# A change to a kernel

A Trainium2 kernel in Tile. Each change is traced through the code before it is run; then its result is given, and at the end why.

## The inputs

From the reference program:

~~~python
kernel_name = 'mk_gps_d1_gnn_r16_1fc262'
~~~

The reference program's inputs, by name, type and shape:

~~~text
x: float32 [3125, 256]
src: int32 [100000]
dst: int32 [100000]
L0_gnn_theta_w: float32 [256, 256]
L0_gnn_theta_b: float32 [256]
L0_gnn_phi_w: float32 [256, 256]
L0_gnn_phi_b: float32 [256]
L0_mix_w_qkv: float32 [1536, 256]
L0_mix_w_out: float32 [256, 512]
L0_mix_b_out: float32 [256]
L0_ffn_Wr: float32 [256, 8]
L0_ffn_br: float32 [8]
L0_ffn_ln_g: float32 [8, 256]
L0_ffn_ln_b: float32 [8, 256]
L0_ffn_W1: float32 [8, 256, 1024]
L0_ffn_b1: float32 [8, 1024]
L0_ffn_W2: float32 [8, 1024, 256]
L0_ffn_b2: float32 [8, 256]
~~~

## The kernel

This version passes the check below. Parts that the changes do not touch are left out, as marked.

~~~python
from contextlib import ExitStack
import concourse.bass as bass
import concourse.tile as tile
from concourse import mybir
from concourse._compat import with_exitstack
from concourse.masks import make_identity
F32 = mybir.dt.float32
BF16 = mybir.dt.bfloat16
I32 = mybir.dt.int32
I16 = mybir.dt.int16
U32 = mybir.dt.uint32
AF = mybir.ActivationFunctionType
OP = mybir.AluOpType
AX = mybir.AxisListType
PSUM = bass.MemoryType.PSUM
DRAM = bass.MemoryType.DRAM
P = 128
N = 3125
NT = 25
NP = NT * P
TAIL = N - (NT - 1) * P
D = 256
NE = 100000
T = 782
EP = P * T
HEADS, DH = 8, 64
INNER = HEADS * DH
E = 8
H = 1024
FC = H // P
SM = 4 + FC
EPS = 1e-5
NEG = -1.0e38
GROUPS = ((12, 25), (6, 12), (1, 6), (0, 1))
STEPS = (240, 161, 228, 153)
CAPS = (512, 256, 256)
G = len(GROUPS)
COL = [sum(STEPS[:g]) for g in range(G + 1)]
W = 8
WN = 5
LAG, STORED, PER_MIX = 6, 4, 6
PER_TILE = (5, 7, 4)
TICK = 1.25
ROWS = 256
KEYS = 391
KR = EP // KEYS
DUMP = NP
MAGIC = 1597463007.0
@with_exitstack
def gps_layer(ctx: ExitStack, tc: tile.TileContext, x, src, dst, thetaT, phiT, gbias, wq, wkvT,
              woT, bout, wr, br, small, w12, b2, out):
    nc = tc.nc
    keep = ctx.enter_context(tc.tile_pool(name="keep", bufs=1))
    dram = ctx.enter_context(tc.tile_pool(name="dram", bufs=1, space=DRAM))
    clock = {"now": 0.0, "edges": 0, "tasks": 0, "pe": 0.0}
    def on_pe(us):
        clock["pe"] = max(clock["pe"], clock["now"]) + us / TICK
    def row_index(ap):
        return bass.IndirectOffsetOnAxis(ap=ap, axis=0)
    issued = []
    ahead = []
    def behind(now):
        for a in now:
            for b in ahead:
                tc.add_manual_dep(a.ins, b.ins.name, mybir.DependencyInfo(
                    mybir.DependencyClass.NoSync, mybir.DependencyReason.DATA), reason="issue order")
        ahead[:] = now
        issued.extend(now)
    moved = []
    def move(queue, to, of):
        now = queue.dma_start(to, of)
        if moved:
            tc.add_manual_dep(now.ins, moved[-1].ins.name, mybir.DependencyInfo(
                mybir.DependencyClass.NoSync, mybir.DependencyReason.DATA), reason="issue order")
        moved[:] = [now]
    def gather(to, table, index):
        got = nc.gpsimd.indirect_dma_start(out=to, out_offset=None, in_=table, in_offset=row_index(index))
        behind([got])
    def scatter(*rows):
        put = []
        for table, index, of in rows:
            put.append(nc.gpsimd.indirect_dma_start(out=table, out_offset=row_index(index), in_=of, in_offset=None))
            for b in put[:-1]:
                tc.declare_no_dep(put[-1].ins, b.ins, reason="distinct rows")
        behind(put)
    b_d = dram.tile([NP, D], F32, name="b_d")
    s_d = dram.tile([EP + 1, D], F32, name="s_d")
    xs_d = [dram.tile([E * cap + 2 * P * (GROUPS[g][1] - GROUPS[g][0]), D], F32, name=f"xs_d{g}")
            for g, cap in enumerate(CAPS)]
    ys_d = [dram.tile([E * cap + 1, D], F32, name=f"ys_d{g}") for g, cap in enumerate(CAPS)]
    ident = keep.tile([P, P], F32, name="ident")
    make_identity(nc, ident)
    win = ExitStack()
    wide = win.enter_context(tc.tile_pool(name="win", bufs=WN))
    mm = win.enter_context(tc.tile_pool(name="mm", bufs=2, space=PSUM))
    early = ExitStack()
    ea = early.enter_context(tc.tile_pool(name="early", bufs=1))
    apart = keep.tile([P, P], F32, name="apart")
    nc.gpsimd.iota(apart, pattern=[[1, P]], base=0, channel_multiplier=-1, allow_small_or_imprecise_dtypes=True)
    before = keep.tile([P, P], F32, name="before")
    nc.vector.tensor_scalar(before, apart, 0.0, None, op0=OP.is_gt)
    def to_next(pool, apart):
        one_more = pool.tile([P, P], F32, name="one_more")
        nc.vector.tensor_scalar(one_more, apart, -1.0, None, op0=OP.is_equal)
        wraps = pool.tile([P, P], F32, name="wraps")
        nc.vector.tensor_scalar(wraps, apart, float(P - 1), None, op0=OP.is_equal)
        return one_more, wraps
    following = to_next(ea, apart)
    one_less = ea.tile([P, P], F32, name="one_less")
    nc.vector.tensor_scalar(one_less, apart, 1.0, None, op0=OP.is_equal)
    wraps_b = ea.tile([P, P], F32, name="wraps_b")
    nc.vector.tensor_scalar(wraps_b, apart, float(1 - P), None, op0=OP.is_equal)
    ones = keep.tile([P, P], F32, name="ones")
    nc.vector.memset(ones, 1.0)
    count = keep.tile([P, E], F32, name="count")
    nc.gpsimd.iota(count, pattern=[[1, E]], base=0, channel_multiplier=0, allow_small_or_imprecise_dtypes=True)
    one_h = keep.tile([P, 1], BF16, name="one_h")
    nc.vector.memset(one_h, 1.0)
    node = keep.tile([P, NT], F32, name="node")
    nc.gpsimd.iota(node, pattern=[[P, NT]], base=0, channel_multiplier=1, allow_small_or_imprecise_dtypes=True)
    lane = node[:, 0:1]
    eps = keep.tile([P, 1], F32, name="eps")
    nc.vector.memset(eps, EPS)
    real = keep.tile([P, 1], F32, name="real")
    nc.vector.tensor_scalar(real, lane, float(TAIL), None, op0=OP.is_lt)
    dstI = ea.tile([P, T], I32, name="dstI")
    srcI = keep.tile([P, T], I32, name="srcI")
    cut = keep.tile([P, T], F32, name="cut")
    x_sb = keep.tile([P, NT, D], F32, name="x_sb")
    SPLIT = GROUPS[0][0]
    xn_lo = keep.tile([P, SPLIT, D], F32, name="xn_lo")
    xn_hi = keep.tile([P, NT - SPLIT, D], F32, name="xn_hi")
    def xn2(i):
        return xn_lo[:, i, :] if i < SPLIT else xn_hi[:, i - SPLIT, :]
    def xnT(i, c=None):
        rows = xn2(i).rearrange("p (c k) -> p c k", c=2)
        return rows if c is None else rows[:, c, :]
    end_i = keep.tile([P, NT], I32, name="end_i")
    to_node = keep.tile([P, G, NT], F32, name="to_node")
    through = keep.tile([P, G, P], BF16, name="through")
    am_w = keep.tile([P, 2, 2 * D], F32, name="am_w")
    bias = keep.tile([1, 2 * D], F32, name="bias")
    wr_sb = keep.tile([P, 2, E], F32, name="wr_sb")
    br_sb = keep.tile([1, E], F32, name="br_sb")
    b2_sb = keep.tile([E, D], F32, name="b2_sb")
    sm = keep.tile([P, SM, E], F32, name="sm")
    table = keep.tile([P, 1], F32, name="table")
    bad = keep.tile([P, 2 * G - 1], F32, name="bad")
    share = keep.tile([P, 2, NT], F32, name="share")
    slot_i = keep.tile([P, 2, NT], I32, name="slot_i")
    from_i = keep.tile([P, 2, NT], I32, name="from_i")
    full = keep.tile([P, E], F32, name="full")
    nc.vector.memset(bad, 0.0)
    def rows_of(of, g):
        return of[P * COL[g]:P * COL[g + 1]].rearrange("(p t) -> p t", t=STEPS[g])
    x_rows = x[0:(NT - 1) * P].rearrange("(i p) d -> p i d", p=P)
    def load_x():
        nc.vector.memset(x_sb[:, NT - 1, :], 0.0)
        for i0 in range(0, NT - 1, 6):
            move(nc.sync, x_sb[:, i0:i0 + 6, :], x_rows[:, i0:i0 + 6, :])
        move(nc.sync, x_sb[0:TAIL, NT - 1, :], x[(NT - 1) * P:N])
    def moments(pool, of, n):
        st = pool.tile([P, nc.vector.BN_STATS_DIM], F32, name=f"st{n}")
        nc.vector.bn_stats(st, of)
        mv = pool.tile([P, nc.vector.BN_AGGR_DIM], F32, name=f"mv{n}")
        nc.vector.bn_aggr(mv, st)
        return mv[:, 0:1], mv[:, 1:2]
    def normalize(to, of, mean, rs):
        nc.vector.tensor_scalar(to, of, mean, rs, op0=OP.subtract, op1=OP.mult)
    def norm_stages(work, ps, i, wb=None, b_rows=None, held=None):
        mean, var = moments(work, x_sb[:, i, :], 0)
        rs = work.tile([P, 1], F32, name="rs")
# ... lines 173 to 175 left out
        xn = work.tile([P, D], F32, name="xn")
        normalize(xn, x_sb[:, i, :], mean, rs)
        tr = ps.tile([P, 2, P], F32, name="tr")
# ... lines 179 to 183 left out
        if wb is not None:
            bp = ps.tile([P, D], F32, name="bp")
# ... lines 186 to 188 left out
            if i % 5 == 0:
                held["bt"] = work.tile([P, 5, D], F32, name="bt", bufs=2)
            nc.scalar.copy(held["bt"][:, i % 5, :], bp)
            if i % 5 == 4:
                move(nc.sync, b_rows[:, i - 4:i + 1, :], held["bt"])
    def skewed(pieces, stages, also):
        pieces = list(pieces)
        for k in range(len(pieces) + max(ago for _, ago in stages)):
            for stage, ago in stages:
                if 0 <= k - ago < len(pieces):
                    next(pieces[k - ago], None)
            if k in also:
                also[k]()
    def search(pool, work, ps, flat):
        table = flat.rearrange("(r t) -> r t", t=KEYS)
        ends = work.tile([P, 2], I32, name="ends")
        with nc.allow_non_contiguous_dma(reason="one edge of each run"):
            for k in range(2):
                move(nc.sync, ends[:, k:k + 1], table[k * P:(k + 1) * P, KEYS - 1:KEYS])
        ends_f = work.tile([P, 2], F32, name="ends_f")
        nc.vector.tensor_copy(ends_f, ends)
        row = work.tile([P, NP], I16, name="row")
        nc.gpsimd.iota(row, pattern=[[1, NP]], base=0, channel_multiplier=0)
        past_p = ps.tile([P, NT, 2], F32, name="past_p")
        for k in range(2):
            past = work.tile([P, NP], BF16, name="past")
# ... lines 215 to 217 left out
        run = pool.tile([P, NT], F32, name="run")
        nc.vector.tensor_reduce(run, past_p, AX.X, OP.add)
        keys = {}
        def fetch():
            run_i = pool.tile([P, NT], I32, name="run_i")
            nc.vector.tensor_copy(run_i, run)
            for i in reversed(range(NT)):
                keys[i] = pool.tile([P, KEYS], I32, name=f"keys{i}")
                gather(keys[i], table, run_i[:, i:i + 1])
        return run, keys, fetch
    def places(pool, ps, run, keys, bound, following):
        upto = pool.tile([P, NT + 1], F32, name="upto")
        nc.vector.memset(upto[:, NT:NT + 1], 0.0)
        for i in reversed(range(NT)):
            hit = pool.tile([P, KEYS], BF16, name="hit", bufs=2)
# ... lines 233 to 236 left out
        next_p = ps.tile([P, NT], F32, name="mm")
# ... lines 238 to 240 left out
        has = pool.tile([P, NT], F32, name="has")
# ... lines 242 to 245 left out
    def borders(pool, ps, firsts, lasts, ok, following):
        n = len(firsts)
        fl = pool.tile([P, 2, n + 1], F32, name="fl")
        for g in range(n):
# ... lines 250 to 253 left out
        next_p = ps.tile([P, n], F32, name="mm")
# ... lines 255 to 257 left out
        to = pool.tile([P, n], F32, name="to")
        nc.vector.tensor_tensor(to, fl[:, 1, 0:n], next_p, OP.not_equal)
        nc.vector.tensor_scalar(to, to, ok, None, op0=OP.mult)
        valid = pool.tile([P, n], F32, name="valid")
        nc.vector.tensor_scalar(valid, fl[:, 1, 0:n], 0.0, None, op0=OP.is_ge)
        nc.vector.tensor_tensor(to, to, valid, OP.mult)
        dump = pool.tile([P, 1], F32, name="dump")
# ... lines 265 to 270 left out
        new = pool.tile([P, P], F32, name="new")
        rows = pool.tile([P, 2, P], F32, name="rows")
        for g in range(n):
            rows_p = ps.tile([P, 2, P], F32, name="mm")
# ... lines 275 to 277 left out
            if g == 0:
                nc.vector.memset(new[:, 0:1], 1.0)
            else:
                nc.vector.tensor_tensor(new[:, 0:1], rows_p[:, 0, 0:1], rows[:, 1, P - 1:P], OP.not_equal)
            rows = pool.tile([P, 2, P], F32, name="rows")
# ... lines 283 to 287 left out
    def cuts(dstI, lo, hi):
        nc.vector.tensor_tensor(cut[:, lo + 1:hi], dstI[:, lo + 1:hi], dstI[:, lo:hi - 1], OP.not_equal)
        nc.vector.tensor_scalar(cut[:, lo + 1:hi], cut[:, lo + 1:hi], NEG, None, op0=OP.mult)
    def fold(g, j, t, last):
        if last is not None:
            nc.vector.scalar_tensor_tensor(g[:, j, :], last, cut[:, t:t + 1], g[:, j, :], op0=OP.add, op1=OP.max)
        return g[:, j, :]
    def carry(pool, ps, g, last, chain, carried):
        lt_p = ps.tile([P, 2, P], F32, name="mm")
# ... lines 297 to 300 left out
        st = pool.tile([P, 2, P], F32, name="ct", bufs=2)
        for c in range(2):
            nc.vector.tensor_tensor_scan(st[:, c, :], through[:, g, :], lt_p[:, c, :],
                                         chain[0][:, c, P - 1:P] if chain else 0.0, op0=OP.add, op1=OP.max)
        chain[:] = [st]
        yield 2
        cr_p = ps.tile([P, D], F32, name="mm")
# ... lines 308 to 311 left out
        cr = pool.tile([P, D + 1], F32, name=f"cr{g}", bufs=1)
# ... lines 313 to 315 left out
    def last_rows(work, i, table):
        r1 = work.tile([P, D], F32, name="r1", bufs=4)
        gather(r1, table, end_i[:, i:i + 1])
        return r1
    def without_edges(ps, i):
        am = ps.tile([P, 2 * D], F32, name="mm")
        nc.tensor.matmul(am, ones[0:1, :], bias, start=True, stop=False)
        for c in range(2):
            nc.tensor.matmul(am, xnT(i, c), am_w[:, c, :], start=False, stop=False)
        nc.tensor.matmul(am[:, D:2 * D], ident, x_sb[:, i, :], start=False, stop=True)
        on_pe(3.1)
        yield 3
        nc.scalar.copy(xn2(i), am[:, 0:D])
        nc.scalar.copy(x_sb[:, i, :], am[:, D:2 * D])
    def roots(work, v):
        y = work.tile([P, 2], F32, name="root")
        nc.vector.tensor_scalar(y.bitcast(I32), v.bitcast(I32), -0.5, MAGIC, op0=OP.mult, op1=OP.add)
        nc.vector.tensor_scalar(v, v, -0.5, None, op0=OP.mult)
        for _ in range(3):
            t = work.tile([P, 2], F32, name="root_t")
            nc.vector.tensor_mul(t, y, y)
            nc.vector.tensor_mul(t, t, v)
            nc.vector.scalar_tensor_tensor(y, t, 1.5, y, op0=OP.add, op1=OP.mult)
        return y
    def token_tile(work, ps, i, r1, slices, carried, top, top_i, newton=False, then=None):
        xi = x_sb[:, i, :]
        at_once = then is not None
        def after(ticks):
            return min(ticks, 1) if at_once else ticks
        picks = []
        for g in slices:
            picks.append(work.tile([P, P], F32, name="oh", bufs=G))
            nc.vector.tensor_scalar(picks[-1], apart, to_node[:, g, i:i + 1], None, op0=OP.is_equal)
        yield after(3)
        while slices[-1] not in carried:
            yield 1
        r2 = ps.tile([P, D + 1], F32, name="am")
        for k, g in enumerate(slices):
            nc.tensor.matmul(r2, picks[k], carried[g], start=(k == 0), stop=(k == len(slices) - 1))
        on_pe(0.65 * len(slices))
        yield after(3)
        none = work.tile([P, 1], F32, name="none")
# ... lines 358 to 364 left out
        rs = work.tile([P, 2], F32, name="rs1")
# ... lines 366 to 368 left out
        if newton:
            rs = roots(work, rs)
            yield 1
        else:
            nc.scalar.activation(rs, rs, AF.Sqrt)
            yield after(4)
            nc.vector.reciprocal(rs, rs)
        off = work.tile([P, 1], F32, name="off")
        nc.vector.scalar_tensor_tensor(off, mean, -1.0, rs[:, 0:1], op0=OP.mult, op1=OP.mult)
        xt = work.tile([P, D], F32, name="xt")
        nc.scalar.activation(xt, xi, AF.Identity, bias=off, scale=rs[:, 0:1])
        if then:
            nc.scalar.activation(table, eps, AF.Gelu)
            both = work.tile([P, 1], F32, name="both")
            nc.vector.tensor_mul(both, rs[:, 0:1], rs[:, 1:2])
            normalize(xn2(i), xi, mean, both)
            then()
        else:
            nc.scalar.activation(xn2(i), xt, AF.Copy, scale=rs[:, 1:2])
        yield after(3)
        tr = ps.tile([P, 2, P], F32, name="mm")
# ... lines 390 to 393 left out
        xtT = work.tile([P, 2, P], F32, name="xtT", bufs=1)
        nc.scalar.copy(xtT, tr)
        yield after(2)
        lg = ps.tile([P, E], F32, name="mm")
        nc.tensor.matmul(lg, ones[0:1, :], br_sb, start=True, stop=False)
        for c in range(2):
            nc.tensor.matmul(lg, xtT[:, c, :], wr_sb[:, c, :], start=False, stop=(c == 1))
        on_pe(0.5)
        yield after(4)
        nc.vector.max(top, lg)
        nc.vector.max_index(top_i, top, lg)
    def shares(ro, i0, i1, top, top_i, made):
        nt = i1 - i0
        s0, s1 = share[:, 0, i0:i1], share[:, 1, i0:i1]
        nc.vector.tensor_sub(s1, top[:, :, 0], top[:, :, 1])
        nc.scalar.activation(s1, s1, AF.Tanh, scale=0.5)
        which = ro.tile([P, nt, 2], F32, name="which")
        nc.vector.tensor_copy(which, top_i[:, :, 0:2])
        pick = ro.tile([P, 2, nt, E], F32, name="pick")
        for k in range(2):
            nc.vector.tensor_tensor(pick[:, k], which[:, :, k:k + 1].to_broadcast([P, nt, E]),
                                    count[:, None, :].to_broadcast([P, nt, E]), OP.is_equal)
        made.append(pick)
        yield 3
        nc.vector.tensor_scalar(s0, s1, 0.5, 0.5, op0=OP.mult, op1=OP.add)
        nc.vector.tensor_scalar(s1, s1, -0.5, 0.5, op0=OP.mult, op1=OP.add)
    def slots(ro, ps, g, half, i0, i1, pick, taken):
        first, cap = GROUPS[g][0], CAPS[g]
        of_group = (GROUPS[g][1] - first) * P
        nt = i1 - i0
        took = ro.tile([P, nt, E], F32, name="took")
        nc.vector.tensor_add(took, pick[:, 0], pick[:, 1])
        if i1 == NT:
            nc.vector.tensor_scalar(took[:, nt - 1, :], took[:, nt - 1, :], real, None, op0=OP.mult)
        cnt_p = ps.tile([P, 2, nt, E], F32, name="mm")
        nc.tensor.matmul(cnt_p[:, 0], before, took, start=True, stop=True)
        nc.tensor.matmul(cnt_p[:, 1], ones, took, start=True, stop=True)
        goes_on = ro.tile([P, E, nt], F32, name="goes_on")
        nc.vector.memset(goes_on, 1.0)
        nc.vector.memset(goes_on[:, :, 0:1], 0.0)
        yield 3
        tot = ro.tile([P, E, nt], F32, name="tot")
        nc.vector.tensor_copy(tot, cnt_p[:, 1].rearrange("p i e -> p e i"))
        upto = ro.tile([P, E, nt], F32, name="upto_e")
        if taken:
            nc.vector.tensor_copy(upto[:, :, 0], tot[:, :, 0])
            nc.vector.tensor_add(tot[:, :, 0], tot[:, :, 0], taken[-1])
        all_in = ro.tile([P, E, nt], F32, name=f"all_in{half}")
        nc.vector.tensor_tensor_scan(all_in.rearrange("p e i -> p (e i)"), goes_on.rearrange("p e i -> p (e i)"),
                                     tot.rearrange("p e i -> p (e i)"), 0.0, op0=OP.mult, op1=OP.add)
        if taken:
            nc.vector.tensor_copy(tot[:, :, 0], upto[:, :, 0])
        taken.append(all_in[:, :, nt - 1])
        nc.vector.tensor_sub(upto, all_in, tot)
        rank = ro.tile([P, nt, E], F32, name="rank")
        nc.vector.tensor_tensor(rank, cnt_p[:, 0], upto.rearrange("p e i -> p i e"), OP.add)
        over = ro.tile([P, nt, E], F32, name="over")
        nc.vector.tensor_scalar(over, rank, float(cap), None, op0=OP.is_ge)
        lost = ro.tile([P, nt, E], F32, name="lost")
        nc.vector.tensor_tensor(lost, over, took, OP.mult)
        nc.vector.tensor_reduce(bad[:, 1 + 2 * g + half:2 + 2 * g + half], lost.rearrange("p i e -> p (i e)"), AX.X, OP.add)
        yield 1
        base = ro.tile([P, E], F32, name="base")
        nc.vector.tensor_scalar(base, count, float(cap), None, op0=OP.mult)
        nc.vector.tensor_tensor(rank, rank, base[:, None, :].to_broadcast([P, nt, E]), OP.add)
        dump = ro.tile([P, nt], F32, name="dump2")
        nc.vector.tensor_scalar(dump, node[:, i0:i1], float(E * cap - first * P), None, op0=OP.add)
        away = ro.tile([P, nt, E], F32, name="away")
        nc.vector.tensor_tensor(away, dump[:, :, None].to_broadcast([P, nt, E]), rank, OP.subtract)
        nc.vector.tensor_tensor(away, away, over, OP.mult)
        nc.vector.tensor_tensor(rank, rank, away, OP.add)
        yield 1
        mine = ro.tile([P, 2, nt, E], F32, name="mine")
        nc.vector.tensor_tensor(mine, pick, rank[:, None, :, :].to_broadcast([P, 2, nt, E]), OP.mult)
        slot_f = ro.tile([P, 2, nt], F32, name="slot_f")
        nc.vector.tensor_reduce(slot_f, mine, AX.X, OP.add)
        nc.vector.tensor_scalar(from_i[:, :, i0:i1], slot_f, float(E * cap), None, op0=OP.min)
        out2 = ro.tile([P, nt], F32, name="out2")
        nc.vector.tensor_scalar(out2, slot_f[:, 1, :], float(E * cap), float(of_group), op0=OP.is_ge, op1=OP.mult)
        nc.vector.tensor_tensor(slot_f[:, 1, :], slot_f[:, 1, :], out2, OP.add)
        nc.vector.tensor_copy(slot_i[:, :, i0:i1], slot_f)
    def rows_in(i):
        return P if i < NT - 1 else TAIL
    HALF = FC * D
    def first_of(w):
        return w.rearrange("p (c f k) -> p c f k", c=2, f=FC)
    def second_of(w):
        return w.rearrange("p (f d) -> p f d", f=FC)
    def load_w(pool, e, queue):
        w = pool.tile([P, 2 * HALF], F32, name="w")
        move(queue, w, w12[e])
        return first_of(w[:, 0:HALF]), second_of(w[:, HALF:2 * HALF])
    class Units:
        def __init__(self, ps, act, n, whole=False):
            self.ps, self.act, self.n, self.behind, self.whole = ps, act, n, None, whole
        def run(self, e, w1t, xe, w2t, done, between):
            n = self.n
            hT = []
            for f in range(FC):
                hp = self.ps.tile([P, ROWS], F32, name="hp")
                for c in range(2):
                    nc.tensor.matmul(hp[:, 0:n], w1t[:, c, f, :], xe[:, c, 0:n], start=(c == 0), stop=(c == 1))
                hT.append(self.act.tile([P, ROWS], F32, name="hT", bufs=14))
                nc.scalar.activation(hT[f][:, 0:n], hp[:, 0:n], AF.Gelu, bias=sm[:, 4 + f, e:e + 1])
                on_pe(n / P * 0.43)
                self.second(f)
                if f in between:
                    between[f]()
                yield
            self.second(FC)
            self.behind = [hT, w2t, done, {}]
        def second(self, f):
            if self.behind is None:
                return
            hT, w2t, done, yp = self.behind
            ns = self.n // P
            per = FC * ns // FC
            if f and f * per % FC == 0:
                done(f * per // FC - 1, yp[f * per // FC - 1])
            if f == FC:
                return
            for k in range(f * per, (f + 1) * per):
                r, q = k // FC, k % FC
                if q == 0:
                    yp[r] = self.ps.tile([P, D], F32, name="yp")
                nc.tensor.matmul(yp[r], hT[q][:, r * P:(r + 1) * P], w2t[:, q, :], start=(q == 0),
                                 stop=(q == FC - 1 and self.whole))
            on_pe(per * 0.43)
        def last(self):
            for f in range(FC + 1):
                self.second(f)
                yield
    def room(least=0.25):
        return max(least, clock["pe"] - clock["now"] - 2)
    class Stream:
        def __init__(self, wts, act, ps):
            self.wts, self.act, self.ps = wts, act, ps
            self.lots, self.through, self.open = [], set(), True
            self.held = {}
        def add(self, g):
            self.lots += [(g, e, h) for e in range(E) for h in range(CAPS[g] // ROWS)]
        def two(self, what, v):
            g, e, h = self.lots[2 * v]
            one = CAPS[g] == 2 * ROWS
            rows = what[g][e * CAPS[g]:e * CAPS[g] + 2 * ROWS]
            return rows.rearrange("(k p s) d -> p k s d", p=P, k=1 if one else 2)
        def at(self, to):
            return xn_hi[:, 4 * to:4 * to + 4, :]
        def as_two(self, rows, v):
            return rows.rearrange("p (k s) d -> p k s d", k=1 if CAPS[self.lots[2 * v][0]] == 2 * ROWS else 2)
        def rows(self, v):
            if 2 * v < len(self.lots) and ("xs", v) not in self.held:
                xs = self.held["xs", v] = self.at(v % 2)
                move(nc.scalar, self.as_two(xs, v), self.two(xs_d, v))
        def turn(self, u):
            if ("xs", u // 2) in self.held and ("tr", u) not in self.held:
                tr = self.held["tr", u] = self.ps.tile([P, 2, ROWS], F32, name="trf", bufs=1)
                for c in range(2):
                    for r in range(ROWS // P):
                        nc.tensor.transpose(tr[:, c, r * P:(r + 1) * P],
                                            self.held["xs", u // 2][:, u % 2 * 2 + r, c * P:(c + 1) * P], ident)
                on_pe(ROWS / P * 0.6)
        def scaled(self, u):
            if ("tr", u) in self.held and ("xe", u) not in self.held:
                e = self.lots[u][1]
                xe = self.held["xe", u] = self.act.tile([P, 2, ROWS], F32, name="xe")
                for c in range(2):
                    nc.scalar.activation(xe[:, c, :], self.held["tr", u][:, c, :], AF.Identity,
                                         bias=sm[:, 2 + c, e:e + 1], scale=sm[:, c, e:e + 1])
        def next_w(self, q):
            self.held["w", q] = load_w(self.wts, q % E, nc.scalar)
        def go(self):
            units = Units(self.ps, self.act, ROWS)
            u, q = 0, -1
            for k in range(3):
                self.next_w(k)
            while True:
                if u == len(self.lots):
                    for _ in units.last():
                        yield room()
                    units.behind = None
                    if not self.open:
                        break
                    while u == len(self.lots):
                        yield 1
                if ("xe", u) not in self.held:
                    self.rows(u // 2)
                    yield 8
                    self.turn(u)
                    yield 2
                    self.scaled(u)
                    yield 2
                g, e, h = self.lots[u]
                v = u // 2
                if u % 2 == 0:
                    ys = self.at(2) if v % 2 else self.act.tile([P, 4, D], F32, name="ys", bufs=1)
                def done(r, yp, u=u, ys=ys):
                    g, e, h = self.lots[u]
                    nc.tensor.matmul(yp, ident[0:E, e:e + 1].to_broadcast([E, P]), b2_sb, start=False, stop=True)
                    nc.scalar.copy(ys[:, u % 2 * 2 + r, :], yp)
                    if u % 2 and r:
                        move(nc.scalar, self.two(ys_d, u // 2), self.as_two(ys, u // 2))
                        if u + 1 == len(self.lots) or self.lots[u + 1][0] != g:
                            self.through.add(g)
                between = {4: lambda: self.turn(u + 1), 6: lambda: self.scaled(u + 1)}
                if u % 2 == 0:
                    between[1] = lambda: self.rows(v + 1)
                if h == 0:
                    q += 1
                    if q:
                        between[7] = lambda: self.next_w(q + 2)
                w1t, w2t = self.held["w", q]
                for _ in units.run(e, w1t, self.held["xe", u], w2t, done, between):
                    yield room()
                u += 1
            self.next_w(q + 3)
            for e in range(3):
                dense_w[e] = self.held["w", q + 1 + e]
            nc.scalar.activation(table, eps, AF.Sqrt)
            dense_half(3, 1, xn_hi[:, 0:FC, :].rearrange("p i d -> p (i d)"))
    def spread(pool, i, pick):
        by = pool.tile([P, 2, E], F32, name="by", bufs=1)
        for k in range(2):
            nc.vector.tensor_scalar(by[:, k, :], pick[:, k, 0, :], share[:, k, i:i + 1], None, op0=OP.mult)
        nc.vector.tensor_add(full, by[:, 0, :], by[:, 1, :])
    def dense_tile(act, ps, mm, i, shared, w, next_w):
        tr = mm.tile([P, 2, P], F32, name="mm")
        for c in range(2):
            nc.tensor.transpose(tr[:, c, :], xn2(i)[:, c * P:(c + 1) * P], ident)
        xT = act.tile([P, 2, P], F32, name="xT", bufs=1)
        nc.vector.tensor_copy(xT, tr)
        held = {}
        yield 1
        def scaled(e):
            if e < E:
                held["xe", e] = act.tile([P, 2, ROWS], F32, name="xe")
                for c in range(2):
                    nc.vector.tensor_scalar(held["xe", e][:, c, 0:P], xT[:, c, :], sm[:, c, e:e + 1],
                                            sm[:, 2 + c, e:e + 1], op0=OP.mult, op1=OP.add)
        scaled(0)
        o = act.tile([P, D], F32, name="o", bufs=1)
        def second_bias():
            bt_p = mm.tile([E, P], F32, name="mm")
            nc.tensor.transpose(bt_p, full, ident)
            bt = act.tile([E, P], F32, name="bt", bufs=1)
            nc.vector.tensor_copy(bt, bt_p)
            held["bt"] = bt
        def add_bias():
            bb = mm.tile([P, D], F32, name="mm")
            nc.tensor.matmul(bb, held["bt"], b2_sb, start=True, stop=True)
            nc.vector.tensor_add(x_sb[:, i, :], x_sb[:, i, :], bb)
        units = Units(ps, act, P, True)
        for e in range(E):
            def done(r, yp, e=e):
                if e == 0:
                    nc.vector.tensor_scalar(o, yp, full[:, 0:1], None, op0=OP.mult)
                else:
                    nc.vector.scalar_tensor_tensor(o, yp, full[:, e:e + 1], o, op0=OP.mult, op1=OP.add)
            between = {1: lambda e=e: scaled(e + 1)}
            if e == 1:
                between.update({3: second_bias, 5: add_bias})
            if e:
                between[7] = lambda e=e: next_w(e - 1)
            while e == 1 and not shared:
                yield 1
            for _ in units.run(e, w[e][0], held["xe", e], w[e][1], done, between):
                yield 1
        nc.vector.tensor_add(o, o, x_sb[:, i, :])
        for _ in units.last():
            yield 1
        n = rows_in(i)
        move(nc.sync, out[i * P:i * P + n, :], o[0:n])
    def all_of(steps):
        for _ in steps:
            pass
    ET = mybir.EngineType
    by_hand = ExitStack()
    by_hand.enter_context(tc.manual_schedule(engines={ET.PE, ET.DVE, ET.Activation, ET.SP}))
    first = ExitStack()
    work = first.enter_context(tc.tile_pool(name="first", bufs=3))
    once = first.enter_context(tc.tile_pool(name="once", bufs=1))
    ps1 = first.enter_context(tc.tile_pool(name="first_p", bufs=2, space=PSUM))
    ps0 = first.enter_context(tc.tile_pool(name="past_p", bufs=1, space=PSUM))
    wb = once.tile([P, 2, D], F32, name="wb")
    move(nc.scalar, am_w[:, :, 0:D], thetaT.rearrange("(c p) o -> p c o", p=P))
    move(nc.scalar, wb, phiT.rearrange("(c p) o -> p c o", p=P))
    run, keys, run_keys = search(ea, once, ps0, dst)
    load_x()
    nc.vector.tensor_sub(wb, wb, am_w[:, :, 0:D])
    for g in range(G):
        move(nc.sync, srcI[:, COL[g]:COL[g + 1]], rows_of(src, g))
        move(nc.sync, dstI[:, COL[g]:COL[g + 1]], rows_of(dst, g))
    b_rows = b_d.rearrange("(i p) d -> p i d", p=P)
    b_held = {}
    skewed((norm_stages(work, ps1, i, wb, b_rows, b_held) for i in range(NT)), ((4, 5), (3, 4), (2, 3), (1, 2), (0, 0)), {8: run_keys})
    first.close()
    ea = early.enter_context(tc.tile_pool(name="early2", bufs=1))
    wkv = ea.tile([P, 2, 2 * INNER], F32, name="wkv")
    move(nc.scalar, wkv, wkvT.rearrange("(c p) e -> p c e", p=P))
    mixp = early.enter_context(tc.tile_pool(name="mix", bufs=2))
    p1 = early.enter_context(tc.tile_pool(name="p1", bufs=1, space=PSUM))
    p2 = early.enter_context(tc.tile_pool(name="p2", bufs=2, space=PSUM))
    wq_sb = ea.tile([P, INNER // P, D], F32, name="wq_sb")
    wo_sb = ea.tile([P, INNER // P, D], F32, name="wo_sb")
    ok = ea.tile([P, 1], F32, name="ok")
    cuts(dstI, 0, STEPS[0])
    def loads():
        am_b = ea.tile([1, 3 * D], F32, name="am_b")
        move(nc.scalar, am_b[:, 0:D], bout)
        move(nc.scalar, am_b[:, D:3 * D], gbias)
        move(nc.scalar, wr_sb, wr.rearrange("(c p) e -> p c e", p=P))
        move(nc.scalar, br_sb, br)
        move(nc.scalar, b2_sb, b2)
        move(nc.scalar, sm, small)
        low = ea.tile([1, D], F32, name="low")
        nc.vector.memset(low, NEG)
        zero = ea.tile([P, 1, D], F32, name="zero")
# ... lines 711 to 713 left out
        nc.vector.tensor_copy(bias[:, D:2 * D], am_b[:, 0:D])
        move(nc.scalar, wq_sb, wq.rearrange("(r p) d -> p r d", p=P))
        move(nc.scalar, wo_sb, woT.rearrange("(r p) o -> p r o", p=P))
        yield 10
        move(nc.scalar, s_d[0:1, :], low)
        for g, cap in enumerate(CAPS):
            move(nc.scalar, ys_d[g][E * cap:E * cap + 1, :], zero[0:1, 0, :])
            fill = xs_d[g][0:E * cap].rearrange("(e p t) d -> e p t d", p=P, e=E)
            for e in range(E):
                yield 6
                move(nc.scalar, fill[e], zero.to_broadcast([P, cap // P, D]))
    def order():
        for g in range(1, G):
            cuts(dstI, COL[g], COL[g + 1])
            yield 1
        fl = ea.tile([P, 2, G + 1], F32, name="fl")
# ... lines 730 to 734 left out
        prev_p = mm.tile([P, G], F32, name="mm")
        nc.tensor.matmul(prev_p, one_less, fl[:, 1, 1:G + 1], start=True, stop=False)
        nc.tensor.matmul(prev_p, wraps_b, fl[:, 1, 0:G], start=False, stop=True)
        rises = ea.tile([P, T - 1], BF16, name="rises")
# ... lines 739 to 742 left out
        flag = ea.tile([P, 2 * G], F32, name="flag")
# ... lines 744 to 748 left out
        rise = ea.tile([P, 1], F32, name="rise")
# ... lines 750 to 752 left out
        all_p = mm.tile([P, 1], F32, name="mm")
# ... lines 754 to 762 left out
    dots_p = p1.tile([P, 4, P], F32, name="dots_p")
    def mixer_weights():
        wm = ea.tile([P, 2 * 2 * HEADS], F32, name="wm")
        wkv_h = wkv.rearrange("p c (h e) -> p (c h) e", e=DH)
        nc.vector.tensor_reduce(wm, wkv_h, AX.X, OP.add)
        nc.vector.tensor_scalar(wm, wm, 1.0 / DH, None, op0=OP.mult)
        nc.vector.tensor_tensor(wkv_h, wkv_h, wm[:, :, None].to_broadcast([P, 4 * HEADS, DH]), OP.subtract)
    def mixer(i):
        kv = p2.tile([P, 2, INNER], F32, name="kv")
# ... lines 772 to 776 left out
        sq = mixp.tile([P, 2 * HEADS, DH], F32, name="sq")
        nc.scalar.activation(sq, kv.rearrange("p k (h e) -> p (k h) e", e=DH), AF.Square)
        vn = mixp.tile([P, INNER], F32, name="vn")
        nc.scalar.copy(vn, kv[:, 1, :])
        yield 3
        var = mixp.tile([P, 2 * HEADS], F32, name="var")
        nc.vector.tensor_reduce(var, sq, AX.X, OP.add)
        yield 2
        rs = mixp.tile([P, 2 * HEADS], F32, name="rsk")
# ... lines 786 to 788 left out
        both = mixp.tile([P, HEADS], F32, name="both")
        nc.vector.tensor_mul(both, rs[:, 0:HEADS], rs[:, HEADS:2 * HEADS])
        kn = mixp.tile([P, HEADS, DH], F32, name="kn")
# ... lines 792 to 795 left out
        for r in range(4):
            nc.tensor.matmul(dots_p[:, r, :], vn[:, r * P:(r + 1) * P], knf[:, r * P:(r + 1) * P],
                             start=(i == 0 and r == 0), stop=(i == NT - 1), skip_group_check=True)
    def mixer_product():
        yield 6
        dt = ea.tile([P, 4, P], F32, name="dt")
# ... lines 802 to 806 left out
        gs = ea.tile([P, 4, D], F32, name="gs")
        for r in range(4):
            gp = mm.tile([P, D], F32, name="mm")
# ... lines 810 to 812 left out
        for c in range(2):
            mp = mm.tile([P, D], F32, name="mm")
# ... lines 815 to 819 left out
    def start(task, at=None):
        clock["tasks"] += 1
        tasks.append([clock["now"] if at is None else at, clock["tasks"], task])
    def tick():
        while True:
            due = [t for t in tasks if t[0] <= clock["now"]]
            if not due:
                return
            one = min(due)
            before_it = len(issued)
            wait = next(one[2], None)
            if wait is None:
                tasks.remove(one)
            else:
                one[0] += wait
            clock["now"] += len(issued) - before_it
    late = ExitStack()
    at_hand = {}
    chain = []
    def open_late():
        early.close()
        for name, n in (("tok", 2), ("route", 1), ("wts", 3), ("act", 2)):
            at_hand[name] = late.enter_context(tc.tile_pool(name=name, bufs=n))
        at_hand["ffp"] = late.enter_context(tc.tile_pool(name="ffp", bufs=2, space=PSUM))
        at_hand["amp"] = late.enter_context(tc.tile_pool(name="amp", bufs=1, space=PSUM))
        at_hand["ffn"] = Stream(at_hand["wts"], at_hand["act"], at_hand["ffp"])
        start(at_hand["ffn"].go())
    class Both:
        def tile(self, shape, dt, name):
            return (at_hand["amp"] if name == "am" else mm).tile(shape, dt, name=name)
# ... lines 850 to 852 left out
    def routed_tile(i, *args, **also):
        yield from token_tile(at_hand["tok"], both_ps, i, *args, **also)
        routed.add(i)
    def dispatch(g, half, i0, i1, top, top_i, taken):
        ro = at_hand["route"]
        while not all(i in routed for i in range(i0, i1)) or len(taken) < half:
            yield 1
        yield 1
        made = []
        at = i0 - GROUPS[g][0]
        rest = shares(ro, i0, i1, top[:, at:at + i1 - i0, :], top_i[:, at:at + i1 - i0, :], made)
        start(rest, clock["now"] + next(rest))
        yield from slots(ro, mm, g, half, i0, i1, made[0], taken)
        yield 3 if g == G - 2 else 6
        put = []
        for i in range(i0, i1):
            n = rows_in(i)
            for k in range(2):
                put.append((xs_d[g][:], slot_i[0:n, k, i:i + 1], xn2(i)[0:n]))
        scatter(*put)
    def group(g):
        i0, i1 = GROUPS[g]
        ro = at_hand["route"]
        top = ro.tile([P, i1 - i0, E], F32, name="top")
        top_i = ro.tile([P, i1 - i0, E], U32, name="top_i")
        rows = s_d[0:1 + P * COL[g + 1], :]
        slices = range(g + 1)
        while g == G - 1 and g - 1 not in at_hand["ffn"].through:
            yield 0.5
        start(carry(at_hand["tok"], mm, g, clock["last"], chain, carried))
        yield STORED if g < G - 1 else STORED - 1
        if g == G - 1:
            shared = []
            dense = dense_tile(at_hand["act"], at_hand["ffp"], mm, 0, shared, dense_w, next_dense)
            start(routed_tile(0, last_rows(at_hand["tok"], 0, rows), slices, carried, top[:, 0, :], top_i[:, 0, :],
                              then=lambda: start(dense)))
            while 0 not in routed:
                yield 1
            made = []
            yield from shares(ro, 0, 1, top, top_i, made)
            spread(at_hand["act"], 0, made[0])
            shared.append(True)
            return
        taken = []
        half = (i0 + i1 + 1) // 2
        waiting = [dispatch(g, 0, i0, half, top, top_i, taken), dispatch(g, 1, half, i1, top, top_i, taken)]
# ... lines 899 to 904 left out
        if g == 0:
            start(rest_without_edges())
        while any(t[2] is one for t in tasks for one in waiting):
            yield 1
        yield 5
# ... lines 910 to 915 left out
    odd = keep.tile([1, 1], I32, name="odd")
    def verdict():
        sum_p = mm.tile([1, 2 * G - 1], F32, name="mm")
        nc.tensor.matmul(sum_p, ones[:, 0:1], bad, start=True, stop=True)
        yield 4
        odd_f = keep.tile([1, 1], F32, name="odd_f")
        nc.vector.tensor_reduce(odd_f, sum_p, AX.X, OP.add)
        nc.vector.tensor_copy(odd, odd_f)
    def rest_without_edges():
        for i in (*range(6, 12), *range(1, 6), 0):
            start(without_edges(mm, i))
            yield 4
    dense_w = {}
    def dense_half(e, k, to):
        move(nc.sync, to, w12[e, :, k * HALF:(k + 1) * HALF])
        dense_w.setdefault(e, []).append((first_of, second_of)[k](to))
    def next_dense(e):
        if e < 3:
            dense_w[e + 5] = load_w(at_hand["wts"], e + 5, nc.sync)
    def combine(g, i, nt):
        y = wide.tile([P, W, D], F32, name="g")
# ... lines 937 to 947 left out
        n = rows_in(i)
        to = out[i * P:i * P + n] if nt == 1 else out[i * P:(i + nt) * P].rearrange("(t p) d -> p t d", p=P)
        move(nc.sync, to, rows[1][0:n, 0, :] if nt == 1 else rows[1])
    def combines(g):
        i0, i1 = GROUPS[g]
        whole = i1 - (i1 == NT)
        for i in range(i0, whole, W // 2):
            nt = min(W // 2, whole - i)
            start(combine(g, i, nt))
            yield 2 * nt
        if i1 == NT:
            start(combine(g, NT - 1, 1))
            yield 2
    def finale():
        for g in range(G - 1):
            while g not in at_hand["ffn"].through:
                yield 1
            yield from combines(g)
            if g == 0:
                for k in range(2):
                    dense_half(4, k, wide.tile([P, HALF], F32, name="g"))
    def starts(g):
        most = STEPS[g] - 6
        n = -(-most // W)
        at = [most * k // n for k in range(n + 1)] + [most + 4, STEPS[g]]
        return [(a, b - a) for a, b in zip(at, at[1:])]
    def folding():
        for g in range(G):
            last = None
            rows = s_d[1 + P * COL[g]:1 + P * COL[g + 1], :].rearrange("(p t) d -> p t d", t=STEPS[g])
            for w, (t0, n) in enumerate(starts(g)):
                for j in range(n):
                    while clock["edges"] < min(COL[g] + t0 + j + LAG, T):
                        yield 1
                    last = fold(wins[g, w], j, COL[g] + t0 + j, last)
                move(nc.sync, rows[:, t0:t0 + n, :], wins[g, w][:, 0:n, :])
            clock["last"] = last
            if g == 0:
# ... lines 986 to 1005 left out
    for g in range(G):
        for w, (t0, n) in enumerate(starts(g)):
            wins[g, w] = wide.tile([P, W, D], F32, name="g")
# ... lines 1009 to 1014 left out
    start(finale())
    while tasks:
        clock["now"] += 1
        clock["edges"] += 1
# ... lines 1019 to 1024 left out
    with tc.If(wrong > 0), tc.tile_pool(name="general", bufs=1) as ge:
        flat_d = dram.tile([EP], I32, name="flat_d")
        dstI = ge.tile([P, T], I32, name="dstI")
        with tc.tile_pool(name="sort", bufs=1) as so, tc.tile_pool(name="sort_w", bufs=2) as sw, \
                tc.tile_pool(name="sort_p", bufs=1, space=PSUM) as ps:
            LOW = 64
            rec = so.tile([P, T, 2], I32, name="rec")
            raw = so.tile([P, T], I32, name="raw")
            nc.sync.dma_start(raw, dst.rearrange("(p t) -> p t", p=P))
            nc.vector.tensor_scalar(rec[:, :, 0], raw, -1.0, float(N - 1), op0=OP.mult, op1=OP.add)
            raw = so.tile([P, T], I32, name="raw")
            nc.sync.dma_start(raw, src.rearrange("(p t) -> p t", p=P))
            nc.vector.tensor_copy(rec[:, :, 1], raw)
            digit = so.tile([P, T], I32, name="digit")
            key = so.tile([P, T], F32, name="key")
            all1 = so.tile([P, T], F32, name="all1")
            nc.vector.memset(all1, 1.0)
            pos = so.tile([P, T], F32, name="pos")
            posI = so.tile([P, T], I32, name="posI")
            num = so.tile([P, LOW], F32, name="num")
            for step in range(2):
                if step == 0:
                    nc.vector.tensor_scalar(digit, rec[:, :, 0], LOW - 1, None, op0=OP.bitwise_and)
                    kinds = LOW
                else:
                    nc.vector.tensor_scalar(digit, rec[:, :, 0], 6, None, op0=OP.logical_shift_right)
                    kinds = NP // LOW
                nc.vector.tensor_copy(key, digit)
                for v in range(kinds):
                    eq = sw.tile([P, T], F32, name="eq")
                    nc.vector.tensor_scalar(eq, key, float(v), None, op0=OP.is_equal)
                    nc.vector.tensor_reduce(num[:, v:v + 1], eq, AX.X, OP.add)
                pre_p = ps.tile([P, LOW], F32, name="pre_p")
                nc.tensor.matmul(pre_p[:, 0:kinds], before, num[:, 0:kinds], start=True, stop=True)
                tot_p = ps.tile([P, LOW], F32, name="tot_p")
                nc.tensor.matmul(tot_p[:, 0:kinds], ones, num[:, 0:kinds], start=True, stop=True)
                tot = sw.tile([P, LOW], F32, name="tot")
                nc.vector.tensor_copy(tot[:, 0:kinds], tot_p[:, 0:kinds])
                base = sw.tile([P, LOW], F32, name="base")
# ... lines 1064 to 1069 left out
                for v in range(kinds):
                    eq = sw.tile([P, T], F32, name="eq")
                    nc.vector.tensor_scalar(eq, key, float(v), None, op0=OP.is_equal)
                    run_ = sw.tile([P, T], F32, name="run")
# ... lines 1074 to 1077 left out
                rec_d = dram.tile([EP, 2], I32, name=f"rec_d{step}")
# ... lines 1079 to 1085 left out
        with tc.tile_pool(name="again", bufs=1) as ag, tc.tile_pool(name="again_w", bufs=2) as aw, \
                tc.tile_pool(name="again_mm", bufs=2, space=PSUM) as ps, \
                tc.tile_pool(name="again_p", bufs=1, space=PSUM) as ps1:
# ... lines 1089 to 1092 left out
            yes = ag.tile([P, 1], F32, name="yes")
# ... lines 1094 to 1101 left out
            for t0 in range(0, T, W):
                n = min(W, T - t0)
                g = aw.tile([P, W, D], F32, name="g")
# ... lines 1105 to 1111 left out
        with tc.tile_pool(name="all", bufs=2) as al, tc.tile_pool(name="all_w", bufs=2) as aw, \
                tc.tile_pool(name="all_p", bufs=2, space=PSUM) as ps, \
                tc.tile_pool(name="all_mm", bufs=1, space=PSUM) as pm:
            for i in range(NT):
                top = al.tile([P, 1, E], F32, name="top")
                top_i = al.tile([P, 1, E], U32, name="top_i")
# ... lines 1118 to 1120 left out
                w = {}
                def next_w(e):
                    if e + 2 < E:
                        w[e + 2] = load_w(aw, e + 2, nc.sync)
                for e in range(-2, 0):
                    next_w(e)
                spread(al, i, made[0])
                all_of(dense_tile(al, ps, pm, i, made, w, next_w))
def kernel(x, src, dst, L0_gnn_theta_w, L0_gnn_theta_b, L0_gnn_phi_w, L0_gnn_phi_b, L0_mix_w_qkv,
           L0_mix_w_out, L0_mix_b_out, L0_ffn_Wr, L0_ffn_br, L0_ffn_ln_g, L0_ffn_ln_b, L0_ffn_W1,
# ... lines 1131 to 1139 left out
    arrays = {
# ... lines 1141 to 1152 left out
        "small": small,
        "w12": np.concatenate([a(L0_ffn_W1).reshape(E, 2, P, H).transpose(0, 2, 1, 3).reshape(E, P, 2 * H),
                               a(L0_ffn_W2).reshape(E, FC, P, D).transpose(0, 2, 1, 3).reshape(E, P, FC * D)], axis=2),
        "b2": a(L0_ffn_b2),
# ... lines 1157 to 1159 left out
    args = [nc.dram_tensor(k, v.shape, mybir.dt.from_np(v.dtype), kind="ExternalInput").ap()
            for k, v in arrays.items()]
    args.append(nc.dram_tensor("out", (N, D), F32, kind="ExternalOutput").ap())
# ... lines 1163 to 1166 left out
~~~

## The check

Each version is built for the chip and then run in the instruction-level simulator with its race detector on. The run must end, and the outputs must be finite and agree with the reference within bounds. A version can fail by a data race, a semaphore race, a deadlock, NaN or inf, wrong values, a read of memory that it has not written, or a refusal by the build. The simulator fills memory that was never written with NaN and refuses most reads of bytes that still belong to an earlier tile. Tile gives a tile its slot at its first write; tiles of one tag take their slots in the order in which the code first writes them, while other ready work may be reordered; a deadlock over slots is found when the kernel is built.

## Change 1, to the kernel above

~~~diff
--- before.py
+++ after.py
@@ -479,9 +479,14 @@
         return w.rearrange("p (c f k) -> p c f k", c=2, f=FC)
     def second_of(w):
         return w.rearrange("p (f d) -> p f d", f=FC)
-    def load_w(pool, e, queue):
+    def load_w(pool, e, queue, parts=None):
         w = pool.tile([P, 2 * HALF], F32, name="w")
-        move(queue, w, w12[e])
+        if parts is None:
+            move(queue, w, w12[e])
+        else:
+            for k in range(0, 2 * HALF, HALF // 2):
+                part = slice(k, k + HALF // 2)
+                parts.append(lambda part=part: move(queue, w[:, part], w12[e, :, part]))
         return first_of(w[:, 0:HALF]), second_of(w[:, HALF:2 * HALF])
     class Units:
         def __init__(self, ps, act, n, whole=False):
@@ -530,6 +535,7 @@
             self.wts, self.act, self.ps = wts, act, ps
             self.lots, self.through, self.open = [], set(), True
             self.held = {}
+            self.parts = []
         def add(self, g):
             self.lots += [(g, e, h) for e in range(E) for h in range(CAPS[g] // ROWS)]
         def two(self, what, v):
@@ -560,8 +566,11 @@
                 for c in range(2):
                     nc.scalar.activation(xe[:, c, :], self.held["tr", u][:, c, :], AF.Identity,
                                          bias=sm[:, 2 + c, e:e + 1], scale=sm[:, c, e:e + 1])
-        def next_w(self, q):
-            self.held["w", q] = load_w(self.wts, q % E, nc.scalar)
+        def next_w(self, q, parts=None):
+            self.held["w", q] = load_w(self.wts, q % E, nc.scalar, parts)
+        def part(self):
+            if self.parts:
+                self.parts.pop(0)()
         def go(self):
             units = Units(self.ps, self.act, ROWS)
             u, q = 0, -1
@@ -601,11 +610,16 @@
                 if h == 0:
                     q += 1
                     if q:
-                        between[7] = lambda: self.next_w(q + 2)
+                        self.next_w(q + 2, self.parts)
+                at_step = dict(between)
+                for f in (1, 3, 5, 7):
+                    between[f] = lambda f=f: ((f > 6 or len(self.parts) > 2) and self.part(), at_step.get(f, int)())
                 w1t, w2t = self.held["w", q]
                 for _ in units.run(e, w1t, self.held["xe", u], w2t, done, between):
                     yield room()
                 u += 1
+            while self.parts:
+                self.part()
             self.next_w(q + 3)
             for e in range(3):
                 dense_w[e] = self.held["w", q + 1 + e]
~~~

### Trace

1. Diff hunks in order.
 - `load_w` gains `parts=None`. Given a list, it calls `pool.tile` for tag "w" but issues no DMA, and appends one lambda per slice of `HALF // 2` columns.
 - `Stream.__init__` gains `self.parts = []`.
 - `next_w` forwards `parts`, and the new `part()` pops and calls the first lambda.
 - `go`: the deferred `between[7] = ... next_w(q + 2)` becomes an immediate `self.next_w(q + 2, self.parts)`. Hooks at f = 1, 3, 5, 7 issue pieces on condition `f > 6 or len(self.parts) > 2` and then run the old hook.
 - The end of `go` drains the pieces before `self.next_w(q + 3)`.
 - Touched: SBUF tag "w" in pool `wts` (3 slots), `w12` reads, and the scalar DMA queue. No PSUM tile is added.

2. Slices. `HALF = FC * D` = 8*256 = 2048, so a tile is 4096 floats, 16 KiB per partition. `range(0, 4096, 1024)` gives k = 0, 1024, 2048, 3072, so four pieces cover 0 to 4095 exactly. `w[:, part]` and `w12[e, :, part]` are both [128, 1024] fp32. `part=part` binds each slice, while `w`, `e` and `queue` belong to their own call. The pool size does not change. Shapes and bounds close here.

3. Hook mechanics. Is an old hook lost or called recursively? `at_step = dict(between)` is copied before the replacement, and `at_step.get(f, int)()` calls the old hook, or `int()`, which is harmless. Hook 1 still runs `rows(v + 1)`; hooks 4 and 6 are untouched. With u = 0, 1 (expert 0), `if q:` is false and the list is empty, so `part()` issues nothing. The first two units match the old ones.

4. Are all pieces written before their expert is read? In group 0, the cap is 512 and each expert has two units. At u = 2 (h = 0, q = 1) the list holds 4. f = 1: 4 > 2, pop, 3 left. f = 3: 3 > 2, pop, 2 left. f = 5: no pop. f = 7: pop, 1 left. At u = 3 (h = 1) the last one goes at f = 7. w3 is read first at u = 6, so its pieces come earlier. In groups 1 and 2, with one unit per expert, the list goes 4 to 1, then 5, 4, 3, 2, 1 over the next unit. The one left of w(q+2) is issued at f = 1 of the next unit, before that expert is computed. The final drain empties the list before `next_w(q + 3)` writes the next "w" tile, so first writes of the tag keep their order. No unwritten read follows from this.

5. Whose slot does the first piece of w(q+2) take? `wts` is opened with n = 3. `for k in range(3): self.next_w(k)` fills the three slots with w0, w1, w2. At u = 2, w3 is the fourth tile, so it needs the slot of w0. A slot is assigned at the first write, so the early `pool.tile` alone costs nothing; the piece popped at f = 1 is the first write.

6. Who still reads w0 at that moment? `Units.run` for u = 1 ends with `self.behind = [hT, w2t, done, {}]`, carrying w0's second half. During u = 2, `self.second(f)` runs `per = FC * ns // FC` = 2 matmuls per step: f = 0 does k = 0, 1; f = 1 does k = 2, 3; f = 4 starts r = 1 with k = 8, 9; f = 7 does k = 14, 15, reading `w2t[:, 6, :]` and `w2t[:, 7, :]`. The hook at f = 1 therefore follows only four of the sixteen reads. Twelve reads of w0, at f = 2..7, are still to come in code order. The old hook at 7 ran after `self.second(7)`, when all sixteen reads had been issued.

7. Question: could the column ranges be disjoint enough to let the piece through? The first piece writes columns 0..1023, the first-matmul weights, while pending reads lie in 2048..4095. However, the write needs ownership of the whole slot for a new tile, and w0's release depends on all its accessors. The range does not help; the scalar-queue DMA must wait for the matmul at f = 7.

8. Can PE reach f = 7 while that DMA waits? The move is issued by `nc.scalar`, and `tc.manual_schedule(engines={ET.PE, ET.DVE, ET.Activation, ET.SP})` keeps the written order on Activation and PE. The Trainium skill's DMA page, in "Anatomy of one DMA", says that a semaphore wait for a DMA sits on the issuing sequencer, so later ACTIVATEs stay behind it.
 - ACT order: Gelu(0), Gelu(1), piece of w3 [waits for w0's release], rows(v+1) if due, Gelu(2), ...
 - PE order: hp(0), second(0), hp(1), second(1), hp(2), second(2), hp(3), second(3), hp(4), ...
 - Tag "hp" is in `ffp` with bufs=2. hp(2) takes the slot of hp(0), free after Gelu(0). hp(3) takes the slot of hp(1), free after Gelu(1). hp(4) needs the slot of hp(2), free only after Gelu(2), which stands behind the waiting DMA.
 - PE stops at hp(4); second(4) to second(7) stand behind it. They hold w0.
 The cycle is: piece of w3 waits for second(7); second(7) follows hp(4); hp(4) waits for Gelu(2); Gelu(2) follows the piece of w3.

9. Does another task break it? Tasks interleaved at `yield room()` add work to the same ordered engines but cannot take second(4) ahead of hp(4), nor Gelu(2) ahead of the DMA. `move` also chains its own later DMAs behind this one, which removes freedom rather than adding any. There is no fourth "w" slot.

10. Other trips. In a single-unit group with one piece left over, f = 1 issues the leftover into a slot already owned, but f = 3 then issues the first piece of w(q+2) while second(4..7) still read w(q-1). There Gelu(4) is behind the DMA, hp(4) and hp(5) can go, and hp(6) waits for Gelu(4), so second(6) and second(7) are shut out as well. The same cycle closes, but u = 2 meets it first. The end of `go` is safe alone: `units.last()` issues all reads before the drain.

11. Weighing. Slices, shapes, hook calls and completeness of the pieces close. The first write of w3 at f = 1 of unit 2 asks for a slot whose last reader lies beyond a PE instruction that needs a later Gelu on the issuing engine. It is certain with the written orders and does not depend on timing, and a deadlock over slots is found during the build. Wrong data in w0 is not expected, because the slot is withheld rather than overwritten. The forecast is a deadlock.

Verdict before the run: it deadlocks (chance of passing: 4 in 100).

### Result

The version deadlocked.

~~~text
DeadlockException: Deadlock detected!
Tile g_4419 (needed by I-4422, InstDMACopy from kernel.py::77) is waiting for a slot of tag 'g' (without tag= or offset=, a tile's tag is its name) of pool 'win' (bufs=5); all of that tag's slots are held by g_4024, g_4102, g_4183, g_4272, g_4348.
Tile w_4075 (needed by I-4099, InstDMACopy from kernel.py::71) is waiting for a slot of tag 'w' (without tag= or offset=, a tile's tag is its name) of pool 'wts' (bufs=3); all of that tag's slots are held by w_2729, w_2731, w_2733.
Tile hp_4133 (needed by I-4134, InstMatmult from kernel.py::500) is waiting for a slot of tag 'hp' (without tag= or offset=, a tile's tag is its name) of pool 'ffp' (bufs=2); all of that tag's slots are held by hp_4106, hp_4117.
If the tiles on a line above must be live at the same time, raise bufs= for their tag or give some of them another tag.
  line 1177, in kernel: with tile.TileContext(nc) as tc:
~~~

## Trying a fix

Steps 6 and 8 found it: `w_4075`, wanted by I-4099, is the piece at f = 1; `w_2729`, `w_2731`, `w_2733` fill the three slots; `hp_4133` (I-4134) is the stopped PE. Its guard is `len(self.parts) > 2`. A bound of 4 holds new pieces until f = 7, step 10 included.

~~~diff
--- before.py
+++ after.py
@@ -614,5 +614,5 @@
                 at_step = dict(between)
                 for f in (1, 3, 5, 7):
-                    between[f] = lambda f=f: ((f > 6 or len(self.parts) > 2) and self.part(), at_step.get(f, int)())
+                    between[f] = lambda f=f: ((f > 6 or len(self.parts) > 4) and self.part(), at_step.get(f, int)())
                 w1t, w2t = self.held["w", q]
                 for _ in units.run(e, w1t, self.held["xe", u], w2t, done, between):
~~~

The early hooks now pop only while older leftovers stand ahead of the four new pieces, so a new tile is first written after `second(7)`. With two units per expert the list goes 4, 3, 2, then 6, 5, 4, 3, 2; with one it goes 7, 6, 5, 4, 3. Leftovers always land in the unit before their expert. The extra DMAs on Activation and in the `move` chain could expose another order fault, but each depends only on earlier code. Chance of passing: 88 in 100.

The patched version passed the check.

The run confirms that a bound of 4 ends the deadlock and leaves no unwritten read; the patched version was not run on a chip. It cures the fault and keeps the four pieces. It gives up the early first piece, and hooks 1, 3 and 5 stay idle in each expert's second unit. "Leftovers always land in the unit before their expert" is false: w3's last goes at f = 3 of unit 4, two units before unit 6, and w25's last three go in the final drain.

## Why change 1 failed

The deciding rule comes from the code and the message: an ordered queue must not wait for a slot whose last reader follows work behind that wait. Before the change, the whole load was issued at hook 7, after `self.second(7)` had issued the last read of the slot's old tile, so nothing that it needed stood behind its wait.

On a chip. The build stops while the instructions are being ordered, so no program exists and nothing reaches a chip.

The trace in hindsight. Steps 5 to 8 decided it, and the first blocked load is the one they name. Step 10's second site, the single-unit groups with the first piece at f = 3, was not run in the failing version, as its build stopped earlier. By the printed code it holds, and the patched version lacks it, since each tile's first piece in a unit now goes at f = 7. The deadlock settles the doubt in step 9 that another task might break the cycle.

Recounted for the patched version: unit 2 takes the list from 4 to 3 at f = 7, and unit 3 from 3 to 2. Unit 4 starts with 6 and pops at f = 1, 3 and 7. The first single-unit expert starts with 6, the later ones with 7, and each ends with 3.

To carry over. When a load into a rotating tile is split and its pieces are issued earlier on a hand-ordered queue, find the first piece and count the reads of the slot's old tile still to be issued. Then check whether any of them depends, directly or through another ordered queue, on later work of that same queue, such as the work that frees a tile.
